# A change to a kernel

A Trainium2 kernel in raw Bass. Each change is traced through the code before it is run; then its result is given, and at the end why.

## The inputs

From the reference program:

~~~python
kernel_name = 'mk_xattn_seq_d2_seqx_r8_2ecdf2'
~~~

The reference program's inputs, by name, type and shape:

~~~text
x: float32 [64, 128, 128]
ctx_1024: float32 [64, 77, 128]
mask_Bx1xSxS2_ff0: float32 [64, 1, 128, 77]
mask_1x1xSxS2_ff0: float32 [1, 1, 128, 77]
mask_1xSxS2_bk1: bool [1, 128, 77]
L0_xattn_ln1_w: float32 [128]
L0_xattn_ln2_w: float32 [128]
L0_xattn_Wq: float32 [128, 1024]
L0_xattn_Wk: float32 [128, 256]
L0_xattn_Wv: float32 [128, 256]
L0_xattn_Wo: float32 [1024, 128]
L0_xattn_Wgate: float32 [128, 512]
L0_xattn_Wup: float32 [128, 512]
L0_xattn_Wdown: float32 [512, 128]
L1_xattn_position_encoding: float32 [1, 512, 128]
L1_xattn_content_bias: float32 [16, 64]
L1_xattn_position_bias: float32 [16, 64]
L1_xattn_segment_encoding: float32 [2, 16, 64]
L1_xattn_segment_bias: float32 [16, 64]
L1_xattn_Wq: float32 [128, 16, 64]
L1_xattn_Wk: float32 [128, 16, 64]
L1_xattn_Wv: float32 [128, 16, 64]
L1_xattn_Wr: float32 [128, 16, 64]
L1_xattn_Wo: float32 [128, 16, 64]
L1_xattn_ln1_gamma: float32 [128]
L1_xattn_ln1_beta: float32 [128]
L1_xattn_W1: float32 [128, 512]
L1_xattn_b1: float32 [512]
L1_xattn_W2: float32 [512, 128]
L1_xattn_b2: float32 [128]
L1_xattn_ln2_gamma: float32 [128]
L1_xattn_ln2_beta: float32 [128]
~~~

## The kernel

This version passes the check below. Parts that the changes do not touch are left out, as marked.

~~~python
from contextlib import ExitStack
import concourse.bass as bass
from concourse import mybir
F32 = mybir.dt.float32
U8 = mybir.dt.uint8
ALU = mybir.AluOpType
ACT = mybir.ActivationFunctionType
AX = mybir.AxisListType
B, S, C, H = 64, 128, 77, 128
NH, D = 16, 64
CC = NH // 2
GKV = 4
FF = 512
FC = FF // 128
J = S + C - 1
CW1 = C + 1
BANKS = [(0, 6), (6, 11), (11, 16)]
# ... lines 18 to 21 left out
EPS0, EPS1 = 1e-6, 1e-12
def at_least(eng, sem, value):
    if isinstance(value, int) and value <= 0:
        return
    eng.wait_ge(sem, value)
def upto_last(count):
    return min(count, B) if isinstance(count, int) else count
# ... lines 29 to 33 left out
        sp.nop(nofuse=True)
def by_pairs(eng, first, end, step):
    with eng.Fori(first // 2, end // 2) as half:
        for k in range(2):
            step(2 * half + (first % 2 + k), (first + k) % 2)
def active(b):
    return not isinstance(b, int) or 0 <= b < B
def steady_and_last(eng, step):
    for t in range(3):
        step(t, t % 2)
    by_pairs(eng, 3, B - 3, step)
    for t in range(B - 3, B + 2):
        step(t, t % 2)
def bcast_mid(ap, n):
    return ap.unsqueeze(1).to_broadcast([ap.shape[0], n, ap.shape[1]])
def bcast_last(ap, n):
    return ap.unsqueeze(2).to_broadcast([ap.shape[0], ap.shape[1], n])
def layer0(nc, d, x1T, ident, ps, halfneg):
    with ExitStack() as ctx:
        def sb(name, shape, dt=F32):
            return ctx.enter_context(nc.sbuf_tensor("l0_" + name, shape, dt))
# ... lines 55 to 58 left out
        wo = sb("wo", [128, CC, H])
# ... lines 60 to 64 left out
        XC = [sb(f"XC{p}", [128, 2, H]) for p in range(2)]
        XT = [sb(f"XT{p}", [128, S]) for p in range(2)]
        CT = [sb(f"CT{p}", [128, C]) for p in range(2)]
# ... lines 68 to 72 left out
        rstd = [sb(f"rstd{p}", [128, 2]) for p in range(2)]
# ... lines 74 to 76 left out
        VA = [sb(f"VA{p}", [C, GKV, D]) for p in range(2)]
# ... lines 78 to 82 left out
        P = sb("P", [128, NH, C])
        MX = sb("MX", [128, NH])
        PT = sb("PT", [C, NH, S])
        RS = sb("RS", [128, NH])
        AT = sb("AT", [128, CC, S])
# ... lines 88 to 96 left out
        HT = sb("HT", [128, FC, S])
# ... lines 98 to 107 left out
        s_ready, s_masked, s_max, s_centred, p_ready = (sem(n) for n in ("s_ready", "s_masked", "s_max", "s_centred", "p_ready"))
        pt_ready, pt_out = sem("pt_ready"), sem("pt_out")
        sum_ready, sum_inv, p_normed = sem("sum_ready"), sem("sum_inv"), sem("p_normed")
        pv_ready, at_out, wo_ready, xp_ready = sem("pv_ready"), sem("at_out"), sem("wo_ready"), sem("xp_ready")
# ... lines 112 to 117 left out
        def _(sp):
            def load(b, p):
                dma_after(sp, squared, b - 1)
                dma_after(sp, q_ready, 2 * (b - 1))
                dma_after(sp, kv_ready, b - 1)
                sp.dma_start(XC[p][:, 0, :], d["x"][b, :, :]).then_inc(x_in[p], 16)
                sp.dma_start(XC[p][0:C, 1, :], d["ctx"][b, :, :]).then_inc(x_in[p], 16)
                sp.dma_start(XT[p][:, :], d["xT"][b, :, :]).then_inc(x_in[p], 16)
                sp.dma_start(CT[p][:, :], d["ctxT"][:, b, :]).then_inc(x_in[p], 16)
# ... lines 127 to 154 left out
        def _(pe):
# ... lines 156 to 172 left out
            def weigh_values(m, p, k):
                pe.wait_ge(pt_out, 4 * m + 2 + 2 * k)
                for u in range(2):
                    g = 2 * k + u
                    mm = nc.tensor.matmul(ps[64 * u:64 * u + 64, 6 + k, :], VA[p][:, g, :],
                                          PT[:, 4 * g:4 * g + 4, :].rearrange("c n q -> c (n q)"), start=True, stop=True)
                mm.then_inc(pv_ready, 1)
# ... lines 180 to 191 left out
            def scores(f):
# ... lines 193 to 201 left out
            def project_out(m):
                pe.wait_ge(at_out, 2 * (m + 1))
                at_least(pe, hnt_out, m)
                for c in range(CC):
                    mm = nc.tensor.matmul(ps[:, 5, 0:H], AT[:, c, :], wo[:, c, :], start=(c == 0), stop=(c == CC - 1))
                mm.then_inc(wo_ready, 1)
            def transpose_normed(e):
                pe.wait_ge(hn_ready, e + 1)
                nc.tensor.transpose(ps[:, 5, 0:S], HN[:, :], ident[:, :]).then_inc(hnt_ready, 1)
# ... lines 211 to 217 left out
            def up(e):
                for k in range(FC):
                    mm = nc.tensor.matmul(ps[:, 4, k * S:(k + 1) * S], wgu[:, FF + k * 128:FF + (k + 1) * 128], HNT[:, :],
                                          start=True, stop=True)
                mm.then_inc(up_ready, 1)
            def down(e, p):
                pe.wait_ge(ht_ready, e + 1)
                for k in range(FC):
                    nc.tensor.matmul(ps[:, 3, 0:S], wd[:, k, :], HT[:, k, :], start=(k == 0), stop=False)
                nc.tensor.matmul(ps[:, 3, 0:S], XP[p][:, :], ident[:, :], start=False, stop=True).then_inc(down_ready, 1)
# ... lines 228 to 261 left out
        def _(act):
            def probs_evict(m):
                at_least(act, pv_ready, 2 * m)
                for g, bank in enumerate((6, 7, 0, 1)):
                    act.wait_ge(pt_ready, 4 * m + g + 1)
                    nc.scalar.copy(PT[:, 4 * g:4 * g + 4, :], ps[0:C, bank, :].rearrange("c (n q) -> c n q", n=4)).then_inc(pt_out, 1)
            def attn_evict(m):
                at_least(act, wo_ready, m)
                for k in range(2):
                    act.wait_ge(pv_ready, 2 * m + k + 1)
                    nc.scalar.copy(AT[:, 4 * k:4 * k + 4, :], ps[:, 6 + k, :].rearrange("c (n q) -> c n q", n=4)).then_inc(at_out, 1)
# ... lines 273 to 282 left out
            def normed_evict(e):
                act.wait_ge(hnt_ready, e + 1)
                at_least(act, up_ready, e)
                nc.scalar.copy(HNT[:, :], ps[:, 5, 0:S]).then_inc(hnt_out, 1)
# ... lines 287 to 290 left out
            def exps(f, k):
                act.wait_ge(s_centred, 2 * f + k + 1)
                nc.scalar.activation(P[:, 8 * k:8 * k + 8, :], P[:, 8 * k:8 * k + 8, :], ACT.Exp).then_inc(p_ready, 1)
# ... lines 294 to 333 left out
        def _(dve):
# ... lines 335 to 347 left out
            def normalise(f):
# ... lines 349 to 410 left out
            for p in range(2):
                last = nc.vector.memset(XC[p][:, :, :], 0.0)
# ... lines 413 to 423 left out
            nc.vector.tensor_scalar(wd[:, :, :], wd[:, :, :], 0.5, None, ALU.mult).then_inc(w_scaled, 1)
            steady_and_last(dve, step)
        @block.gpsimd
        def _(pool):
            def centre(f):
                for k in range(2):
                    pool.wait_ge(s_max, 2 * f + k + 1)
                    nc.gpsimd.tensor_tensor(P[:, 8 * k:8 * k + 8, :], P[:, 8 * k:8 * k + 8, :],
                                            bcast_last(MX[:, 8 * k:8 * k + 8], C), ALU.subtract).then_inc(s_centred, 1)
            def rope_cos(f):
                pool.wait_ge(q_out, 2 * (f + 1))
                at_least(pool, qt_ready, 2 * f)
                nc.gpsimd.tensor_tensor(QA[:, :, :], QE[:, :].rearrange("p (n d) -> p n d", d=D), bcast_mid(rope_q[:, 0:D], NH),
                                        ALU.mult).then_inc(q_cos, 1)
            def rope_sum(f):
                pool.wait_ge(q_cos, f + 1)
                pool.wait_ge(q_sin, f + 1)
                nc.gpsimd.tensor_tensor(QA[:, :, :], QA[:, :, :], QB[:, :, :], ALU.add).then_inc(q_roped, 1)
            def rope_keys(f):
# ... lines 443 to 451 left out
                nc.gpsimd.tensor_tensor(kb[:, :, h:], k[:, :, 0:h], bcast_mid(rope_k[:, D + h:], GKV), ALU.mult).then_inc(k_parts, 1)
                pool.wait_ge(k_parts, f + 1)
                nc.gpsimd.tensor_tensor(KA[:, :], KA[:, :], KB[:, :], ALU.add).then_inc(k_roped, 1)
            def rstd_x(f, p):
# ... lines 456 to 458 left out
                nc.gpsimd.tensor_tensor(rstd[p][:, :], ms[:, :], halfneg[:, 0:2], ALU.pow).then_inc(rstd_ready, 1)
# ... lines 460 to 480 left out
def prepare1(nc, d, t, ident, ones, ps):
    MT, GM, WT, U, DW, DC, ctxT = t["MT"], t["GM"], t["WT"], t["U"], t["DW"], t["DC"], t["ctxT"]
    with ExitStack() as ctx:
        def sb(name, shape, dt=F32):
            return ctx.enter_context(nc.sbuf_tensor("pr_" + name, shape, dt))
# ... lines 486 to 511 left out
        def _(pe):
# ... lines 513 to 527 left out
            pe.wait_ge(r_out, 2 * CC)
# ... lines 529 to 574 left out
        def _(dve):
            dve.wait_ge(w_in, 96)
            nc.vector.memset(U[:, :, :], 0.0).then_inc(dse_out, 0 + 1)
            nc.vector.tensor_tensor(dse[:, :], se1, se0, ALU.subtract).then_inc(small_out, 1)
            dve.wait_ge(small_out, 1)
            nc.vector.tensor_tensor(pr[:, 0, :], sbias, se0, ALU.mult)
            nc.vector.tensor_tensor(pr[:, 1, :], sbias, dse[:, :], ALU.mult).then_inc(small_out, 1)
            for c in range(CC):
                dve.wait_ge(r_ready, c + 1)
                nc.vector.tensor_scalar(rS[:, c, :], ps[:, c, 0:J], se0[:, c:c + 1], None, ALU.add).then_inc(rs_out, 1)
                nc.vector.tensor_copy(rT[:, c, :], ps[:, c, 0:J]).then_inc(r_out, 1)
            for c in range(CC):
                dve.wait_ge(r_out, c + 1)
                nc.vector.tensor_scalar(rT[:, c, :], rT[:, c, :], pb[:, c:c + 1], None, ALU.mult).then_inc(r_out, 1)
            s = 0
            for table in (GM, WT):
                for n in range(NH):
                    dve.wait_ge(step_ready, s + 1)
                    nc.vector.tensor_scalar(table[:, n, :], ps[:, s % 8, 0:J], SCALE, None, ALU.mult).then_inc(step_out, 1)
                    s += 1
            for g in range(4):
                dve.wait_ge(step_ready, s + 1)
                first = 8 * (g // 2) + g % 2
                nc.vector.tensor_scalar(MT[:, first:first + 7:2, :], ps[:, s % 8, :].rearrange("p (n h) -> p n h", n=4), SCALE, None,
                                        ALU.mult).then_inc(step_out, 1)
                s += 1
            for table in (cw, DW):
                for u in range(2):
                    dve.wait_ge(step_ready, s + 1)
                    nc.vector.tensor_scalar(table[:, u:NH:2], ps[:, s % 8, 0:CC], SCALE, None, ALU.mult).then_inc(step_out, 1)
                    s += 1
            for u in range(2):
                dve.wait_ge(step_ready, s + 1)
                nc.vector.tensor_scalar(bc[:, u:NH:2], ps[:, s % 8, 0:CC], SCALE, None, ALU.mult)
                nc.vector.tensor_scalar(DC[:, u:NH:2], ps[:, s % 8, CC:2 * CC], SCALE, None, ALU.mult).then_inc(step_out, 1)
                s += 1
            dve.wait_ge(step_out, s)
            nc.vector.tensor_tensor(WT[:, :, :], WT[:, :, :], bcast_last(bc[:, :], J), ALU.add).then_inc(consts, 1)
# ... lines 613 to 619 left out
def position_terms(nc, t, bd, x1T, ps):
    GM, WT, U = t["GM"], t["WT"], t["U"]
    with ExitStack() as ctx:
        def sb(name, shape, dt=F32):
            return ctx.enter_context(nc.sbuf_tensor("pt_" + name, shape, dt))
# ... lines 625 to 629 left out
        stored = [sem(f"stored{p}") for p in range(2)]
        block = ctx.enter_context(nc.Block())
        def loop(eng, step):
            step(0, 0)
            step(1, 1)
            by_pairs(eng, 2, S // 2, step)
        @block.scalar
        def _(act):
            def step(k, p):
                at_least(act, g_ready, 3 * (k - 1))
                nc.scalar.copy(xq[p][:, :, :], x1T[:, :, bass.ds(2 * k, 2)].rearrange("p b s -> p s b")).then_inc(xq_ready, 1)
            loop(act, step)
        @block.tensor
        def _(pe):
            def step(k, p):
                pe.wait_ge(xq_ready, k + 1)
                at_least(pe, w_added, 3 * (k - 1))
                for g, (a, z) in enumerate(BANKS):
                    nc.tensor.matmul(ps[:, 3 * p + g, 0:(z - a) * CW1], xq[p][:, :, :].rearrange("p s b -> p (s b)"),
                                     GM[:, a:z, bass.ds(S - 2 - 2 * k, CW1)], start=True, stop=True).then_inc(g_ready, 1)
            loop(pe, step)
        @block.vector
        def _(dve):
            def step(k, p):
                at_least(dve, stored[p], 16 * (k - p))
                for g, (a, z) in enumerate(BANKS):
                    dve.wait_ge(g_ready, 3 * k + g + 1)
                    nc.vector.tensor_tensor(ev[p][:, a:z, :], ps[:, 3 * p + g, 0:(z - a) * CW1].rearrange("p (n c) -> p n c", c=CW1),
                                            WT[:, a:z, bass.ds(S - 2 - 2 * k, CW1)], ALU.add).then_inc(w_added, 1)
            loop(dve, step)
        @block.gpsimd
        def _(pool):
            def step(k, p):
                pool.wait_ge(w_added, 3 * k + 3)
                nc.gpsimd.tensor_tensor(ev[p][:, :, :], ev[p][:, :, :], U[:, :, :], ALU.add).then_inc(u_added, 1)
            loop(pool, step)
        @block.sync
        def _(sp):
            def step(k, p):
                dma_after(sp, u_added, k + 1)
                for s in range(2):
                    sp.dma_start(bd[:, 2 * k + s, :], ev[p][64 * s:64 * s + 64, :, :].rearrange("b n c -> b (n c)")).then_inc(stored[p], 16)
            loop(sp, step)
            for p in range(2):
                sp.wait_ge(stored[p], 32 * (S // 4))
def layer1(nc, d, t, bd, out, x1T, ident, ps, halfneg):
    MT, DW, DC, ctxT = t["MT"], t["DW"], t["DC"], t["ctxT"]
    with ExitStack() as ctx:
        def sb(name, shape, dt=F32):
            return ctx.enter_context(nc.sbuf_tensor("l1_" + name, shape, dt))
        def sem(name):
            return ctx.enter_context(nc.semaphore("l1_" + name))
        wv = sb("wv", [128, NH * D])
        wo = sb("wo", [128, CC, H])
        w1 = sb("w1", [128, FF])
        w2 = sb("w2", [128, FC, H])
        b1 = sb("b1", [128, FC])
        rows = sb("rows", [128, 5, H])
        seg8 = sb("seg8", [128, C], U8)
        seg = sb("seg", [128, C])
        nm = sb("nm", [128, C])
        XT = [sb(f"XT{p}", [128, S]) for p in range(2)]
        CT = [sb(f"CT{p}", [128, C]) for p in range(2)]
        BD = [sb(f"BD{p}", [128, NH, CW1]) for p in range(2)]
        DS = sb("DS", [128, NH])
        T = sb("T", [128, NH, C])
        Z = sb("Z", [128, NH, 2, C])
        X1 = [sb(f"X1{p}", [128, H]) for p in range(2)]
        VA = [sb(f"VA{p}", [C, NH, D]) for p in range(2)]
        P = sb("P", [128, NH, C])
        MX = sb("MX", [128, NH])
        PT = sb("PT", [C, NH, S])
        RS = sb("RS", [128, NH])
        AT = sb("AT", [128, CC, S])
        Y = sb("Y", [128, 2, H])
        st = sb("st", [128, 2, 6])
        mv = sb("mv", [128, 2, 2])
        ve = sb("ve", [128, 2])
# ... lines 708 to 714 stand in the diff
        w_in = sem("w_in")
# ... lines 716 to 726 stand in the diff
            def load(b, p):
                dma_after(sp, e["t_ready"], b - 1)
                v = bd[b, :, :].rearrange("(k s) e -> s k e", s=2)
                for s in range(2):
                    w = NH * CW1 - 1
                    sp.dma_start(BD[p][s:128:2, :, :].rearrange("q n c -> q (n c)")[:, 0:w], v[s, :, 1 - s:1 - s + w]).then_inc(bd_in[p], 16)
            load(0, 0)
            load(1, 1)
            for tile, n in ((wv, "wv1"), (w1, "w1"), (b1, "b1"), (seg8, "seg"), (nm, "cmask")):
                sp.dma_start(tile[:, :], d[n]).then_inc(w_in, 16)
# ... lines 737 to 766 stand in the diff
                    at_least(pe, e["s_added"], 3 * f)
                for k in range(3):
                    if part == 1:
                        pe.wait_ge(e["z_out"], 3 * f + k + 1)
                    a, z = Z_HEADS[3 * part + k]
                    for n in range(a, z):
                        w = 2 * C
# ... lines 774 to 817 stand in the diff
                else:
                    pe.wait_ge(e["s_added"], 3 * f)
# ... lines 820 to 878 stand in the diff
                if part == 0:
                    at_least(act, e["s_ready"], 3 * f)
                for k in range(3 * part, 3 * part + 3):
                    a, z = Z_HEADS[k]
                    act.wait_ge(e["z_ready"], 3 * f + k + 1)
# ... lines 884 to 898 stand in the diff
                for k in range(FC):
                    last = nc.scalar.activation(HT[:, k, :], ps[:, 6, k * S:(k + 1) * S], ACT.Relu, bias=b1[:, k:k + 1])
                last.then_inc(e["ht_out"], 1)
            def values_evict(f, p):
# ... lines 903 to 972 stand in the diff
                nc.vector.tensor_tensor(T[:, :, :], T[:, :, :], BD[p][:, :, 0:C], ALU.add).then_inc(e["t_ready"], 1)
            def add_max(f):
                at_least(dve, e["pt_ready"], 4 * f)
                at_least(dve, e["s_centred"], 3 * f)
                dve.wait_ge(e["t_ready"], f + 1)
                for k, (a, z) in enumerate(BANKS):
                    dve.wait_ge(e["s_ready"], 3 * f + k + 1)
                    nc.vector.tensor_tensor(P[:, a:z, :], ps[:, k, 0:(z - a) * C].rearrange("p (n c) -> p n c", c=C),
# ... lines 981 to 1048 stand in the diff
                    nc.gpsimd.tensor_tensor(P[:, a:z, :], P[:, a:z, :], bcast_last(MX[:, a:z], C), ALU.subtract) \
                        .then_inc(e["s_centred"], 1)
            def segments(f):
# ... lines 1052 to 1089 stand in the diff
            return ctx.enter_context(nc.sbuf_tensor(name, shape, dt))
        ps = ctx.enter_context(nc.psum_tensor("ps", [128, 8, BANK], F32))
        bd = nc.dram_tensor("bd_scratch", [B, S, NH * CW1], F32, kind="Internal").ap()
        ident = sb("ident", [128, 128])
        ones = sb("ones", [128, 128])
        halfneg = sb("halfneg", [128, 2])
        x1T = sb("x1T", [128, B, S])
        c_in = ctx.enter_context(nc.semaphore("c_in"))
        with nc.Block() as block:
            @block.sync
            def _(sp):
                sp.dma_start(ident[:, :], d["ident"]).then_inc(c_in, 16)
                sp.wait_ge(c_in, 16)
            @block.vector
            def _(dve):
                nc.vector.memset(ones[:, :], 1.0)
                nc.vector.memset(halfneg[:, :], -0.5)
        layer0(nc, d, x1T, ident, ps, halfneg)
        t = {"MT": sb("MT", [128, NH, H]), "DW": sb("DW", [128, NH]), "DC": sb("DC", [128, NH]), "ctxT": sb("ctxT", [128, B, C])}
        with nc.sbuf_tensor("GM", [128, NH, J], F32) as GM, nc.sbuf_tensor("WT", [128, NH, J], F32) as WT, \
                nc.sbuf_tensor("U", [128, NH, CW1], F32) as U:
            t.update(GM=GM, WT=WT, U=U)
            prepare1(nc, d, t, ident, ones, ps)
            position_terms(nc, t, bd, x1T, ps)
        layer1(nc, d, t, bd, out, x1T, ident, ps, halfneg)
def layouts(i):
# ... lines 1116 to 1124 left out
    d["mask"] = a["mask_Bx1xSxS2_ff0"].reshape(B, S, C)
    d["cmask"] = a["mask_1x1xSxS2_ff0"].reshape(S, C)
    d["seg"] = a["mask_1xSxS2_bk1"].reshape(S, C)
    d["wq0"] = a[L0 + "Wq"].reshape(H, NH, D)[:, order].reshape(H, NH * D)
    d["wkv0"] = np.concatenate([a[L0 + "Wk"], a[L0 + "Wv"]], axis=1)
    d["wo0"] = a[L0 + "Wo"].reshape(NH, D, H)[order].reshape(CC, 128, H).transpose(1, 0, 2)
    d["wgu"] = np.concatenate([a[L0 + "Wgate"], a[L0 + "Wup"]], axis=1)
    d["wd"] = a[L0 + "Wdown"].reshape(FC, 128, H).transpose(1, 0, 2)
    d["lns"] = np.stack([a[L0 + "ln1_w"], a[L0 + "ln2_w"]], axis=1)
    d["wqT"] = a[L1 + "Wq"].reshape(H, CC, 128).transpose(2, 1, 0)
    d["wkT"] = a[L1 + "Wk"].reshape(H, CC, 128).transpose(2, 1, 0)
    d["wr1"] = a[L1 + "Wr"].reshape(H, NH * D)
# ... lines 1137 to 1139 left out
    d["small"] = np.stack([s.reshape(CC, 128).T for s in small], axis=1)
    d["wv1"] = a[L1 + "Wv"].reshape(H, NH * D)
    d["wo1"] = a[L1 + "Wo"].reshape(H, CC, 128).transpose(2, 1, 0)
    d["w1"] = a[L1 + "W1"]
    d["w2"] = a[L1 + "W2"].reshape(FC, 128, H).transpose(1, 0, 2)
    d["b1"] = a[L1 + "b1"].reshape(FC, 128).T
    d["rows"] = np.stack([a[L1 + n] for n in ("ln1_gamma", "ln1_beta", "b2", "ln2_gamma", "ln2_beta")])
    inv = (1.0 / 10000.0 ** (np.arange(0, D, 2, dtype=np.float32) / np.float32(D))).astype(np.float32)
    ang = np.arange(S, dtype=np.float32)[:, None] * inv[None, :]
# ... lines 1149 to 1151 left out
    d["ident"] = np.eye(128, dtype=np.float32)
    return {k: np.ascontiguousarray(v) for k, v in d.items()}
def kernel(**inputs):
# ... lines 1155 to 1162 left out
    out = nc.dram_tensor("out_0_dram", (B, S, H), F32, kind="ExternalOutput").ap()
# ... lines 1164 to 1166 left out
~~~

## The check

Each version is built for the chip and then run in the instruction-level simulator with its race detector on. The run must end, and the outputs must be finite and agree with the reference within bounds. A version can fail by a data race, a semaphore race, a deadlock, NaN or inf, wrong values, a read of memory that it has not written, or a refusal by the build. The simulator fills memory that was never written with NaN and refuses most reads of bytes that still belong to an earlier tile.

## Change 1, to the kernel above

~~~diff
--- before.py
+++ after.py
@@ -708,7 +708,7 @@
         rs = sb("rs", [128, 2])
         NRM = sb("NRM", [128, 2, H])
         Z1 = sb("Z1", [128, H])
-        ZB = sb("ZB", [128, H])
+        ZB = [sb(f"ZB{p}", [128, H]) for p in range(2)]
         ZT = sb("ZT", [128, S])
         HT = sb("HT", [128, FC, S])
         OUT = [sb(f"OUT{p}", [128, H]) for p in range(2)]
@@ -716,11 +716,12 @@
         bd_in = [sem(f"bd_in{p}") for p in range(2)]
         stored = [sem(f"stored{p}") for p in range(2)]
         names = ("seg_ready xt_ready dd_ready ds_ready t_seg bd_masked t_ready z_ready z_out v_ready v_out s_ready s_added s_max "
-                 "s_centred p_ready pt_ready pt_out pt_out_v sum_ready sum_inv p_normed pv_ready at_out wo_ready "
+                 "s_centred p_ready pt_ready pt_out sum_ready sum_inv p_normed pv_ready at_out wo_ready "
                  "y_ready stat1 var1 rstd1 nrm1 z1_ready zb_ready zt_ready zt_out h_ready ht_out down_ready "
                  "w_ready stat2 var2 rstd2 nrm2 out_ready").split()
         e = {n: sem(n) for n in names}
         NW = 8
+        ONE, MLP, ROW, SEG = slice(0, 128), slice(128, 256), slice(256, 384), slice(384, 384 + NH)
         block = ctx.enter_context(nc.Block())
         @block.sync
         def _(sp):
@@ -737,30 +738,29 @@
             sp.dma_start(wo[:, :, :], d["wo1"]).then_inc(w_in, 16)
             sp.dma_start(w2[:, :, :], d["w2"]).then_inc(w_in, 16)
             sp.dma_start(rows[:, :, :], d["rows"].partition_broadcast(128)).then_inc(w_in, 16)
-            def step(b, p):
-                load(b, p)
-                store(b - 3, 1 - p)
             def store(b, p):
                 dma_after(sp, e["out_ready"], b + 1)
                 sp.dma_start(out[b, :, :], OUT[p][:, :]).then_inc(stored[p], 16)
-            load(2, 0)
-            by_pairs(sp, 3, B - 1, step)
-            step(B - 1, 1)
-            store(B - 3, 1)
-            store(B - 2, 0)
-            store(B - 1, 1)
+            def step(b, p):
+                load(b, p)
+                store(b - 5, 1 - p)
+            for b in range(2, 5):
+                load(b, b % 2)
+            step(5, 1)
+            by_pairs(sp, 6, B, step)
+            for b in range(B - 5, B):
+                store(b, b % 2)
             for p in range(2):
                 sp.wait_ge(stored[p], 16 * (B // 2))
         @block.tensor
         def _(pe):
-            def rows_and_segments(f, p, rows_of=True, more=True):
-                if rows_of:
-                    at_least(pe, e["pt_out_v"], f)
-                    at_least(pe, e["v_out"], 2 * f + 2)
-                    mm = nc.tensor.transpose(ps[:, 7, 128:256], XT[p][:, :], ident[:, :])
-                if more:
+            def rows_and_segments(f, p):
+                at_least(pe, e["ds_ready"], f + 1)
+                if active(f):
+                    mm = nc.tensor.transpose(ps[:, 7, ROW], XT[p][:, :], ident[:, :])
+                if active(f + 1):
                     pe.wait_ge(e["xt_ready"], f + 2)
-                    mm = nc.tensor.matmul(ps[:, 7, 0:NH], XT[1 - p][:, :], DW[:, :], start=True, stop=True)
+                    mm = nc.tensor.matmul(ps[:, 7, SEG], XT[1 - p][:, :], DW[:, :], start=True, stop=True)
                 mm.then_inc(e["dd_ready"], 1)
             def fold_context(f, part):
                 if part == 0:
@@ -774,44 +774,6 @@
                         mm = nc.tensor.matmul(ps[:, k, (n - a) * w:(n - a + 1) * w], MT[:, n, :],
                                               ctxT[:, bass.ds(f, 2), :].rearrange("p b c -> p (b c)"), start=True, stop=True)
                     mm.then_inc(e["z_ready"], 1)
-            def transpose_probs(m, groups):
-                if groups[0] == 0:
-                    at_least(pe, e["at_out"], 2 * m)
-                    at_least(pe, e["w_ready"], m - 1)
-                for g in groups:
-                    bank = (3, 4, 5, 7)[g]
-                    pe.wait_ge(e["p_normed"], 3 * m + min(g + 1, 3))
-                    if g >= 2:
-                        pe.wait_ge(e["v_out"], min(2 * m + g + 1, 2 * B) if isinstance(m, int) else 2 * m + g + 1)
-                    if g == 3:
-                        pe.wait_ge(e["ds_ready"], m + 2)
-                    for n in range(4 * g, 4 * g + 4):
-                        mm = nc.tensor.transpose(ps[0:C, bank, (n % 4) * S:(n % 4 + 1) * S], P[:, n, :], ident[:, :])
-                    mm.then_inc(e["pt_ready"], 1)
-            def transpose_normed(b):
-                pe.wait_ge(e["z1_ready"], b + 1)
-                nc.tensor.transpose(ps[:, 6, 0:S], Z1[:, :], ident[:, :]).then_inc(e["zt_ready"], 1)
-            def up(b):
-                pe.wait_ge(e["zt_out"], b + 1)
-                for k in range(FC):
-                    mm = nc.tensor.matmul(ps[:, 6, k * S:(k + 1) * S], w1[:, k * 128:(k + 1) * 128], ZT[:, :], start=True, stop=True)
-                mm.then_inc(e["h_ready"], 1)
-            def weigh_values(m, p, k):
-                pe.wait_ge(e["pt_out"], 3 * m + 2 + k)
-                if k == 1:
-                    pe.wait_ge(e["pt_out_v"], m + 1)
-                for c in range(4 * k, 4 * k + 4):
-                    for u in range(2):
-                        mm = nc.tensor.matmul(ps[64 * u:64 * u + 64, 3 + k, (c % 4) * S:(c % 4 + 1) * S], VA[p][:, 2 * c + u, :],
-                                              PT[:, 2 * c + u, :], start=True, stop=True)
-                mm.then_inc(e["pv_ready"], 1)
-            def values(f, p):
-                at_least(pe, e["w_ready"], f - 2)
-                at_least(pe, e["pt_out"], 3 * (f - 1))
-                pe.wait_ge(e["ds_ready"], f + 1)
-                for k, bank in enumerate((5, 7)):
-                    nc.tensor.matmul(ps[0:C, bank, :], CT[p][:, :], wv[:, k * 512:(k + 1) * 512], start=True, stop=True) \
-                        .then_inc(e["v_ready"], 1)
             def scores(f, p):
                 if p == 0:
                     pe.wait_ge(e["z_out"], 3 * f + 6)
@@ -820,59 +782,83 @@
                 for k, (a, z) in enumerate(BANKS):
                     nc.tensor.matmul(ps[:, k, 0:(z - a) * C], XT[p][:, :], Z[:, a:z, p, :],
                                      start=True, stop=True).then_inc(e["s_ready"], 1)
+            def values(f, p):
+                at_least(pe, e["at_out"], 2 * f)
+                for k in range(2):
+                    nc.tensor.matmul(ps[0:C, 4 + k, :], CT[p][:, :], wv[:, k * 512:(k + 1) * 512], start=True, stop=True) \
+                        .then_inc(e["v_ready"], 1)
+            def transpose_probs(m):
+                for g, bank in enumerate((3, 4, 5, 3)):
+                    pe.wait_ge(e["p_normed"], 3 * m + min(g + 1, 3))
+                    if g == 1:
+                        pe.wait_ge(e["v_out"], 2 * (m + 1))
+                    if g == 3:
+                        pe.wait_ge(e["pt_out"], 4 * m + 1)
+                    for n in range(4 * g, 4 * g + 4):
+                        mm = nc.tensor.transpose(ps[0:C, bank, (n % 4) * S:(n % 4 + 1) * S], P[:, n, :], ident[:, :])
+                    mm.then_inc(e["pt_ready"], 1)
+            def weigh_values(m, p, k):
+                pe.wait_ge(e["pt_out"], 4 * m + 2 + 2 * k)
+                for c in range(4 * k, 4 * k + 4):
+                    for u in range(2):
+                        mm = nc.tensor.matmul(ps[64 * u:64 * u + 64, 4 + k, (c % 4) * S:(c % 4 + 1) * S], VA[p][:, 2 * c + u, :],
+                                              PT[:, 2 * c + u, :], start=True, stop=True)
+                mm.then_inc(e["pv_ready"], 1)
+            def project_out(m):
+                pe.wait_ge(e["at_out"], 2 * (m + 1))
+                at_least(pe, e["zt_out"], m)
+                for c in range(CC):
+                    mm = nc.tensor.matmul(ps[:, 7, ONE], AT[:, c, :], wo[:, c, :], start=(c == 0), stop=(c == CC - 1))
+                mm.then_inc(e["wo_ready"], 1)
+            def transpose_normed(b):
+                pe.wait_ge(e["z1_ready"], b + 1)
+                nc.tensor.transpose(ps[:, 7, ONE], Z1[:, :], ident[:, :]).then_inc(e["zt_ready"], 1)
+            def up(b):
+                pe.wait_ge(e["zt_out"], b + 1)
+                at_least(pe, e["ht_out"], b)
+                for k in range(FC):
+                    mm = nc.tensor.matmul(ps[:, 6, k * S:(k + 1) * S], w1[:, k * 128:(k + 1) * 128], ZT[:, :], start=True, stop=True)
+                mm.then_inc(e["h_ready"], 1)
             def down(b):
                 pe.wait_ge(e["ht_out"], b + 1)
                 at_least(pe, e["w_ready"], b)
                 for k in range(FC):
-                    mm = nc.tensor.matmul(ps[:, 5, 0:H], HT[:, k, :], w2[:, k, :], start=(k == 0), stop=(k == FC - 1))
+                    mm = nc.tensor.matmul(ps[:, 7, MLP], HT[:, k, :], w2[:, k, :], start=(k == 0), stop=(k == FC - 1))
                 mm.then_inc(e["down_ready"], 1)
-            def project_out(m, p):
-                pe.wait_ge(e["at_out"], 2 * (m + 1))
-                for c in range(CC):
-                    mm = nc.tensor.matmul(ps[:, 6, 0:H], AT[:, c, :], wo[:, c, :], start=(c == 0), stop=(c == CC - 1))
-                mm.then_inc(e["wo_ready"], 1)
-            def step(t, p, front=True, mid=True, end=True, more=True):
-                if front:
+            def step(t, p):
+                if active(t):
+                    transpose_probs(t)
+                if p == 1 and active(t + 1):
+                    fold_context(t + 1, 1)
+                if active(t):
+                    weigh_values(t, p, 0)
+                    weigh_values(t, p, 1)
+                if active(t - 1):
+                    transpose_normed(t - 1)
+                if active(t - 2):
+                    down(t - 2)
+                if active(t + 1):
+                    scores(t + 1, 1 - p)
+                if active(t + 1) or active(t + 2):
+                    rows_and_segments(t + 1, 1 - p)
+                if active(t - 1):
+                    up(t - 1)
+                if active(t + 1):
                     values(t + 1, 1 - p)
-                    if p == 1:
-                        fold_context(t + 1, 0)
-                if mid:
-                    transpose_probs(t, (0, 1, 2))
-                if end:
-                    transpose_normed(t - 1)
-                if mid:
-                    transpose_probs(t, (3,))
-                if front and p == 1:
-                    fold_context(t + 1, 1)
-                if mid:
-                    weigh_values(t, p, 0)
-                if end:
-                    up(t - 1)
-                if mid:
-                    weigh_values(t, p, 1)
-                if front:
-                    scores(t + 1, 1 - p)
-                    rows_and_segments(t + 1, 1 - p, more=more)
-                if end:
-                    down(t - 1)
-                if mid:
-                    project_out(t, p)
+                if active(t):
+                    project_out(t)
+                if p == 0 and active(t + 2):
+                    fold_context(t + 2, 0)
             pe.wait_ge(w_in, 16 * NW)
-            rows_and_segments(-1, 1, rows_of=False)
-            step(-1, 1, mid=False, end=False)
-            step(0, 0, end=False)
-            step(1, 1)
-            step(2, 0)
-            by_pairs(pe, 3, B - 3, step)
-            step(B - 3, 1)
-            step(B - 2, 0, more=False)
-            step(B - 1, 1, front=False)
-            step(B, 0, front=False, mid=False)
+            for t in range(-3, 0):
+                step(t, t % 2)
+            steady_and_last(pe, step)
         @block.scalar
         def _(act):
             def fetch(f, p):
                 if not isinstance(f, int) or f >= 2:
                     act.wait_ge(e["dd_ready"], f)
+                    act.wait_ge(e["v_ready"], 2 * (f - 1))
                 nc.scalar.copy(XT[p][:, :], x1T[:, f, :])
                 nc.scalar.copy(CT[p][:, :], ctxT[:, f, :]).then_inc(e["xt_ready"], 1)
             def fold_evict(f, part):
@@ -884,15 +870,23 @@
                     nc.scalar.copy(Z[:, a:z, :, :].rearrange("p n b c -> p (n b c)"), ps[:, k % 3, 0:(z - a) * 2 * C]) \
                         .then_inc(e["z_out"], 1)
             def probs_evict(m):
-                for g, bank in enumerate((3, 4, 5)):
+                at_least(act, e["pv_ready"], 2 * m)
+                for g, bank in enumerate((3, 4, 5, 3)):
                     act.wait_ge(e["pt_ready"], 4 * m + g + 1)
-                    if g == 0:
-                        at_least(act, e["pv_ready"], 2 * m)
                     nc.scalar.copy(PT[:, 4 * g:4 * g + 4, :], ps[0:C, bank, :].rearrange("c (n q) -> c n q", n=4)).then_inc(e["pt_out"], 1)
+            def attn_evict(m):
+                at_least(act, e["wo_ready"], m)
+                for k in range(2):
+                    act.wait_ge(e["pv_ready"], 2 * m + k + 1)
+                    nc.scalar.copy(AT[:, 4 * k:4 * k + 4, :], ps[:, 4 + k, :].rearrange("c (n q) -> c n q", n=4)).then_inc(e["at_out"], 1)
             def normed_evict(b):
                 act.wait_ge(e["zt_ready"], b + 1)
                 at_least(act, e["h_ready"], b)
-                nc.scalar.copy(ZT[:, :], ps[:, 6, 0:S]).then_inc(e["zt_out"], 1)
+                nc.scalar.copy(ZT[:, :], ps[:, 7, ONE]).then_inc(e["zt_out"], 1)
+            def exps(f):
+                for k, (a, z) in enumerate(BANKS):
+                    act.wait_ge(e["s_centred"], 3 * f + k + 1)
+                    nc.scalar.activation(P[:, a:z, :], P[:, a:z, :], ACT.Exp).then_inc(e["p_ready"], 1)
             def relu(b):
                 act.wait_ge(e["h_ready"], b + 1)
                 at_least(act, e["down_ready"], b)
@@ -903,70 +897,32 @@
                 at_least(act, e["pv_ready"], 2 * (f - 1))
                 for k in range(2):
                     act.wait_ge(e["v_ready"], 2 * f + k + 1)
-                    nc.scalar.copy(VA[p][:, 8 * k:8 * k + 8, :], ps[0:C, 5 + 2 * k, :].rearrange("c (n d) -> c n d", d=D)).then_inc(e["v_out"], 1)
-            def exps(f):
-                for k, (a, z) in enumerate(BANKS):
-                    act.wait_ge(e["s_centred"], 3 * f + k + 1)
-                    nc.scalar.activation(P[:, a:z, :], P[:, a:z, :], ACT.Exp).then_inc(e["p_ready"], 1)
-            def attn_evict(m):
-                at_least(act, e["wo_ready"], m)
-                for k in range(2):
-                    act.wait_ge(e["pv_ready"], 2 * m + k + 1)
-                    nc.scalar.copy(AT[:, 4 * k:4 * k + 4, :], ps[:, 3 + k, :].rearrange("c (n q) -> c n q", n=4)).then_inc(e["at_out"], 1)
-            def step(t, p, front=True, mid=True, end=True, more=True):
-                if front and more:
-                    fetch(t + 2, p)
-                if front:
+                    nc.scalar.copy(VA[p][:, 8 * k:8 * k + 8, :], ps[0:C, 4 + k, :].rearrange("c (n d) -> c n d", d=D)).then_inc(e["v_out"], 1)
+            def step(t, p):
+                if active(t):
+                    probs_evict(t)
+                if p == 1 and active(t + 1):
+                    fold_evict(t + 1, 1)
+                if active(t):
+                    attn_evict(t)
+                if active(t - 1):
+                    normed_evict(t - 1)
+                if active(t + 1):
+                    exps(t + 1)
+                if active(t - 1):
+                    relu(t - 1)
+                if active(t + 1):
                     values_evict(t + 1, 1 - p)
-                    if p == 1:
-                        fold_evict(t + 1, 0)
-                if mid:
-                    probs_evict(t)
-                if front and p == 1:
-                    fold_evict(t + 1, 1)
-                if end:
-                    normed_evict(t - 1)
-                    relu(t - 1)
-                if mid:
-                    attn_evict(t)
-                if front:
-                    exps(t + 1)
+                if active(t + 3):
+                    fetch(t + 3, 1 - p)
+                if p == 0 and active(t + 2):
+                    fold_evict(t + 2, 0)
             act.wait_ge(w_in, 16 * NW)
-            fetch(0, 0)
-            step(-1, 1, mid=False, end=False)
-            step(0, 0, end=False)
-            step(1, 1)
-            step(2, 0)
-            by_pairs(act, 3, B - 3, step)
-            step(B - 3, 1)
-            step(B - 2, 0, more=False)
-            step(B - 1, 1, front=False)
-            step(B, 0, front=False, mid=False)
+            for t in range(-3, 0):
+                step(t, t % 2)
+            steady_and_last(act, step)
         @block.vector
         def _(dve):
-            def rows_and_segments(f, p, rows_of=True, more=True):
-                dve.wait_ge(e["dd_ready"], f + 2)
-                if more:
-                    at_least(dve, e["t_seg"], f + 1)
-                    last = nc.vector.tensor_tensor(DS[:, :], ps[:, 7, 0:NH], DC[:, :], ALU.add)
-                if rows_of:
-                    at_least(dve, e["y_ready"], f - 1)
-                    last = nc.vector.tensor_copy(X1[p][:, :], ps[:, 7, 128:256])
-                last.then_inc(e["ds_ready"], 1)
-            def probs_evict(m):
-                dve.wait_ge(e["pt_ready"], 4 * (m + 1))
-                at_least(dve, e["pv_ready"], 2 * m)
-                nc.vector.tensor_copy(PT[:, 12:16, :], ps[0:C, 7, :].rearrange("c (n q) -> c n q", n=4)).then_inc(e["pt_out_v"], 1)
-            def normalise(f):
-                for k, (a, z) in enumerate(BANKS):
-                    dve.wait_ge(e["p_ready"], 3 * f + k + 1)
-                    at_least(dve, e["p_normed"], 3 * f)
-                    nc.vector.tensor_reduce(RS[:, a:z], P[:, a:z, :], AX.X, ALU.add).then_inc(e["sum_ready"], 1)
-                    dve.wait_ge(e["sum_ready"], 3 * f + k + 1)
-                    nc.vector.reciprocal(RS[:, a:z], RS[:, a:z]).then_inc(e["sum_inv"], 1)
-                    dve.wait_ge(e["sum_inv"], 3 * f + k + 1)
-                    nc.vector.tensor_tensor(P[:, a:z, :], P[:, a:z, :], bcast_last(RS[:, a:z], C), ALU.mult) \
-                        .then_inc(e["p_normed"], 1)
             def add_positions(f, p):
                 dve.wait_ge(e["t_seg"], f + 1)
                 dve.wait_ge(e["bd_masked"], f + 1)
@@ -981,68 +937,83 @@
                                             T[:, a:z, :], ALU.add).then_inc(e["s_added"], 1)
                     dve.wait_ge(e["s_added"], 3 * f + k + 1)
                     nc.vector.tensor_reduce(MX[:, a:z], P[:, a:z, :], AX.X, ALU.max).then_inc(e["s_max"], 1)
-            def layer_norm(k, b, source_ready, outp, done, scale_row, shift_row):
-                stat, var, rstd, nrm = (e[n + str(k + 1)] for n in ("stat", "var", "rstd", "nrm"))
-                dve.wait_ge(source_ready, b + 1)
-                at_least(dve, stat, 2 * b)
-                nc.vector.bn_stats(st[:, k, :], Y[:, k, :]).then_inc(stat, 1)
-                dve.wait_ge(stat, 2 * b + 1)
-                dve.nop(nofuse=True)
-                nc.vector.bn_aggr(mv[:, k, :], st[:, k, :]).then_inc(stat, 1)
-                dve.wait_ge(stat, 2 * b + 2)
-                nc.vector.tensor_scalar(ve[:, k:k + 1], mv[:, k, 1:2], EPS1, None, ALU.add).then_inc(var, 1)
-                nc.vector.scalar_tensor_tensor(NRM[:, k, :], Y[:, k, :], mv[:, k, 0:1], rows[:, scale_row, :],
-                                               ALU.subtract, ALU.mult).then_inc(nrm, 1)
-                dve.wait_ge(nrm, b + 1)
-                dve.wait_ge(rstd, b + 1)
-                nc.vector.scalar_tensor_tensor(outp, NRM[:, k, :], rs[:, k:k + 1], rows[:, shift_row, :],
-                                               ALU.mult, ALU.add).then_inc(done, 1)
-            def norm1(m, p):
-                dve.wait_ge(e["wo_ready"], m + 1)
-                nc.vector.tensor_tensor(Y[:, 0, :], ps[:, 6, 0:H], X1[p][:, :], ALU.add).then_inc(e["y_ready"], 1)
-                at_least(dve, e["zt_ready"], m)
-                at_least(dve, e["zb_ready"], m)
-                layer_norm(0, m, e["y_ready"], Z1[:, :], e["z1_ready"], 0, 1)
-            def mlp_residual(b):
+            def rows_and_segments(f, p):
+                dve.wait_ge(e["dd_ready"], f + 2)
+                if active(f + 1):
+                    at_least(dve, e["t_seg"], f + 1)
+                    last = nc.vector.tensor_tensor(DS[:, :], ps[:, 7, SEG], DC[:, :], ALU.add)
+                if active(f):
+                    at_least(dve, e["y_ready"], f - 1)
+                    last = nc.vector.tensor_copy(X1[p][:, :], ps[:, 7, ROW])
+                last.then_inc(e["ds_ready"], 1)
+            def normalise(f):
+                for k, (a, z) in enumerate(BANKS):
+                    dve.wait_ge(e["p_ready"], 3 * f + k + 1)
+                    at_least(dve, e["p_normed"], 3 * f)
+                    nc.vector.tensor_reduce(RS[:, a:z], P[:, a:z, :], AX.X, ALU.add).then_inc(e["sum_ready"], 1)
+                    dve.wait_ge(e["sum_ready"], 3 * f + k + 1)
+                    nc.vector.reciprocal(RS[:, a:z], RS[:, a:z]).then_inc(e["sum_inv"], 1)
+                    dve.wait_ge(e["sum_inv"], 3 * f + k + 1)
+                    nc.vector.tensor_tensor(P[:, a:z, :], P[:, a:z, :], bcast_last(RS[:, a:z], C), ALU.mult) \
+                        .then_inc(e["p_normed"], 1)
+            def mlp_residual(b, p):
                 dve.wait_ge(e["down_ready"], b + 1)
                 dve.wait_ge(e["zb_ready"], b + 1)
-                nc.vector.tensor_tensor(Y[:, 1, :], ps[:, 5, 0:H], ZB[:, :], ALU.add).then_inc(e["w_ready"], 1)
-            def norm2(b, p):
-                at_least(dve, stored[p], 8 * (b - p))
-                layer_norm(1, b, e["w_ready"], OUT[p][:, :], e["out_ready"], 3, 4)
-            def step(t, p, front=True, mid=True, end=True, more=True):
-                if mid:
-                    probs_evict(t)
-                if front:
-                    add_positions(t + 1, 1 - p)
+                nc.vector.tensor_tensor(Y[:, 1, :], ps[:, 7, MLP], ZB[p][:, :], ALU.add).then_inc(e["w_ready"], 1)
+            def attn_residual(m, p):
+                dve.wait_ge(e["wo_ready"], m + 1)
+                nc.vector.tensor_tensor(Y[:, 0, :], ps[:, 7, ONE], X1[p][:, :], ALU.add).then_inc(e["y_ready"], 1)
+            def norms(m, p):
+                which = [(k, b) for k, b in ((0, m), (1, m - 2)) if active(b)]
+                stat, var, rstd, nrm = ([e[f"{n}{k + 1}"] for k in range(2)] for n in ("stat", "var", "rstd", "nrm"))
+                for k, b in which:
+                    dve.wait_ge((e["y_ready"], e["w_ready"])[k], b + 1)
+                    at_least(dve, stat[k], 2 * b)
+                    nc.vector.bn_stats(st[:, k, :], Y[:, k, :]).then_inc(stat[k], 1)
+                for k, b in which:
+                    dve.wait_ge(stat[k], 2 * b + 1)
+                    dve.nop(nofuse=True)
+                    nc.vector.bn_aggr(mv[:, k, :], st[:, k, :]).then_inc(stat[k], 1)
+                for k, b in which:
+                    dve.wait_ge(stat[k], 2 * b + 2)
+                    nc.vector.tensor_scalar(ve[:, k:k + 1], mv[:, k, 1:2], EPS1, None, ALU.add).then_inc(var[k], 1)
+                for k, b in which:
+                    nc.vector.scalar_tensor_tensor(NRM[:, k, :], Y[:, k, :], mv[:, k, 0:1], rows[:, 3 * k, :],
+                                                   ALU.subtract, ALU.mult).then_inc(nrm[k], 1)
+                for k, b in which:
+                    if k == 0:
+                        at_least(dve, e["zt_ready"], b)
+                        at_least(dve, e["zb_ready"], b)
+                        to, done = Z1, e["z1_ready"]
+                    else:
+                        at_least(dve, stored[p], 8 * (b - p))
+                        to, done = OUT[p], e["out_ready"]
+                    dve.wait_ge(nrm[k], b + 1)
+                    dve.wait_ge(rstd[k], b + 1)
+                    nc.vector.scalar_tensor_tensor(to[:, :], NRM[:, k, :], rs[:, k:k + 1], rows[:, 3 * k + 1, :],
+                                                   ALU.mult, ALU.add).then_inc(done, 1)
+            def step(t, p):
+                if active(t + 1):
                     add_max(t + 1)
-                if end:
-                    mlp_residual(t - 1)
-                if front:
-                    rows_and_segments(t + 1, 1 - p, more=more)
+                if active(t + 1) or active(t + 2):
+                    rows_and_segments(t + 1, 1 - p)
+                if active(t - 2):
+                    mlp_residual(t - 2, p)
+                if active(t + 1):
                     normalise(t + 1)
-                if mid:
-                    norm1(t, p)
-                if end:
-                    norm2(t - 1, 1 - p)
+                if active(t):
+                    attn_residual(t, p)
+                norms(t, p)
+                if active(t + 2):
+                    add_positions(t + 2, p)
             dve.wait_ge(w_in, 16 * NW)
             nc.vector.tensor_copy(seg[:, :], seg8[:, :])
             nc.vector.tensor_scalar(nm[:, :], nm[:, :], -1e30, None, ALU.mult).then_inc(e["seg_ready"], 1)
-            rows_and_segments(-1, 1, rows_of=False)
-            step(-1, 1, mid=False, end=False)
-            step(0, 0, end=False)
-            step(1, 1)
-            step(2, 0)
-            by_pairs(dve, 3, B - 3, step)
-            step(B - 3, 1)
-            step(B - 2, 0, more=False)
-            step(B - 1, 1, front=False)
-            step(B, 0, front=False, mid=False)
+            for t in range(-3, 0):
+                step(t, t % 2)
+            steady_and_last(dve, step)
         @block.gpsimd
         def _(pool):
-            def masked_positions(f, p):
-                pool.wait_ge(bd_in[p], 16 * (f - p) + 32)
-                nc.gpsimd.tensor_tensor(BD[p][:, :, 0:C], BD[p][:, :, 0:C], bcast_mid(nm[:, :], NH), ALU.add).then_inc(e["bd_masked"], 1)
             def centre(f):
                 for k, (a, z) in enumerate(BANKS):
                     pool.wait_ge(e["s_max"], 3 * f + k + 1)
@@ -1052,38 +1023,34 @@
                 pool.wait_ge(e["ds_ready"], f + 1)
                 at_least(pool, e["s_added"], 3 * f)
                 nc.gpsimd.tensor_tensor(T[:, :, :], bcast_mid(seg[:, :], NH), bcast_last(DS[:, :], C), ALU.mult).then_inc(e["t_seg"], 1)
+            def masked_positions(f, p):
+                pool.wait_ge(bd_in[p], 16 * (f - p) + 32)
+                nc.gpsimd.tensor_tensor(BD[p][:, :, 0:C], BD[p][:, :, 0:C], bcast_mid(nm[:, :], NH), ALU.add).then_inc(e["bd_masked"], 1)
             def rstd(k, b):
                 pool.wait_ge(e[f"var{k + 1}"], b + 1)
                 nc.gpsimd.tensor_tensor(rs[:, k:k + 1], ve[:, k:k + 1], halfneg[:, 0:1], ALU.pow).then_inc(e[f"rstd{k + 1}"], 1)
-            def residual_bias(m):
+            def residual_bias(m, p):
                 pool.wait_ge(e["z1_ready"], m + 1)
-                at_least(pool, e["w_ready"], m)
-                nc.gpsimd.tensor_tensor(ZB[:, :], Z1[:, :], rows[:, 2, :], ALU.add).then_inc(e["zb_ready"], 1)
-            def step(t, p, front=True, mid=True, end=True, more=True):
-                if front:
+                at_least(pool, e["w_ready"], m - 1)
+                nc.gpsimd.tensor_tensor(ZB[p][:, :], Z1[:, :], rows[:, 2, :], ALU.add).then_inc(e["zb_ready"], 1)
+            def step(t, p):
+                if active(t + 1):
                     centre(t + 1)
-                if mid:
+                if active(t + 2):
+                    segments(t + 2)
+                if active(t):
                     rstd(0, t)
-                if end:
-                    rstd(1, t - 1)
-                if mid:
-                    residual_bias(t)
-                if front and more:
-                    masked_positions(t + 2, p)
-                    segments(t + 2)
+                if active(t - 2):
+                    rstd(1, t - 2)
+                if active(t):
+                    residual_bias(t, p)
+                if active(t + 3):
+                    masked_positions(t + 3, 1 - p)
             pool.wait_ge(w_in, 16 * NW)
             pool.wait_ge(e["seg_ready"], 1)
-            masked_positions(0, 0)
-            segments(0)
-            step(-1, 1, mid=False, end=False)
-            step(0, 0, end=False)
-            step(1, 1)
-            step(2, 0)
-            by_pairs(pool, 3, B - 3, step)
-            step(B - 3, 1)
-            step(B - 2, 0, more=False)
-            step(B - 1, 1, front=False)
-            step(B, 0, front=False, mid=False)
+            for t in range(-3, 0):
+                step(t, t % 2)
+            steady_and_last(pool, step)
 def build(nc, d, out):
     with ExitStack() as ctx:
         def sb(name, shape, dt=F32):
~~~

### Trace

1. Hunks in order.
   - `ZB` becomes two tiles, `pt_out_v` goes, and the slices ONE, MLP, ROW and SEG are defined, all inside bank 7.
   - sync: `store` lags `load` by 5.
   - tensor: transposed probabilities use banks 3, 4, 5, 3; values and weighted values use 4 and 5; `up` uses 6; `project_out` and `transpose_normed` use 7 ONE; `down` uses 7 MLP; rows and segments use 7 ROW and SEG. `down` lags by two steps.
   - scalar: evicts all four probability groups, and prefetches with `fetch(t+3)`.
   - vector: `norms` interleaves norm 1 of `m` with norm 2 of `m-2`; `add_positions` moves to `t+2`.
   - gpsimd: `segments(t+2)`, `masked_positions(t+3)`, two-tile `ZB`.

2. Trip ranges. `steady_and_last` runs 0..2, then pairs 3..60, then 61..65, after -3..-1. Norm 2 and `down` reach b=63 at t=65. Sync: loads 0..4 come first, `step(5,1)` stores 0, `by_pairs(6,64)` stores 1..58, and the tail stores 59..63. Each parity receives 32 stores, which is 512 = 16*(B//2). The counts close.

3. Does the start deadlock? Scalar t=-3 runs `fetch(0,0)`. Tensor t=-2 waits `xt_ready` 1 and gives `dd_ready` 1; vector writes DS and gives `ds_ready` 1; gpsimd `segments(0)` follows, then `add_positions(0)`. At t=-1 tensor `rows_and_segments(0,0)` needs `xt_ready` 2, which `fetch(1,1)` gave at t=-2. `fetch(2,0)` needs `dd_ready` 2 and `v_ready` 2, both from tensor t=-1. The chain advances.

4. Are XT and CT overwritten early? `fetch(f)` waits `dd_ready` f, meaning `rows_and_segments(f-2)`, issued after `scores(f-2)` on the in-order matmul stream. `v_ready` 2*(f-1) covers `values(f-2)` reading CT. At f=3 these are 3 and 4. Both tiles are free by then.

5. Banks 3 to 5 with `pt_out_v` gone. `transpose_probs` g=3 reuses bank 3 after `pt_out` 4m+1. `weigh_values` waits 4m+2 for bank 4 and 4m+4 for bank 5, where g=2 gave 4m+3. `values(t+1)` waits `at_out` 2(t+1), and g=1 waits `v_out` 2(m+1). Next trip's bank 3 is covered by the 4m+4 already awaited. PT is guarded by `pv_ready` 2m. Whole banks are ordered here.

6. Banks 0 to 2. `fold_context(t+2,0)` waits `s_added` 3f; for f=2 that is 6, after `add_max(1)`. Scores for odd f wait 3f, and for even f wait `z_out` 3f+6. `fold_evict` part 0 waits `s_ready` 3f before replacing Z. These are ordered.

7. T, DS, BD. `segments(t+2)` waits `ds_ready` t+3 and `s_added` 3(t+2), both met by vector step t before its `norms`. Vector's DS write waits `t_seg` t+2 from the previous step. `load(b)` waits `t_ready` b-1, which is `add_positions(b-2)`. For f=2, `bd_in` is 16*2+32 = 64, two loads of two DMAs.

8. ZB, Z1, OUT. `residual_bias(m,p)` waits `w_ready` m-1, that is `mlp_residual(m-2)`, the last reader of the same parity. `mlp_residual(t-2,p)` reads that parity. Z1 is guarded by `zt_ready` and `zb_ready`. OUT waits 8*(b-p): b=2 gives 16, one store; `store(0)` sits behind `load(5)`, which needs `t_ready` 4 from vector step 1, so there is no cycle.

9. Statistics. Each k keeps its `stat`, `var`, `rstd` and `nrm` counts: two stat increments per b, one of each other. `ve` is reused only after the prior `rstd` wait, and NRM only after the next `stat` waits. These are scalar and vector operations with legal operands.

10. Bank 7, by bytes. ONE: `project_out(m)` waits `zt_out` m; `transpose_normed(b)` waits `z1_ready`, after the vector read of ONE. MLP: `down(b)` waits `w_ready` b. ROW and SEG: `ds_ready` f+1. No byte is overwritten unread. Each accumulation group is issued without another group in its midst, so the written bits stay sound.

11. Bank 7, by bank. The Trainium skill's PSUM page says that two engines in one bank and quadrant at once collide even at disjoint columns, and that guarding must go by bank and quadrant. Is the scalar read of ONE ordered with `down`? At t=5 tensor issues `transpose_normed(4)`, giving `zt_ready` 5, then `down(3)` into MLP. `down(3)` waits `ht_out` 4 and `w_ready` 3, both produced in step 4. Scalar `normed_evict(4)` reads `ps[:, 7, ONE]` after `zt_ready` 5. Tensor first waits for its `zt_out` 5 in `up(4)`, after `down(3)`, scores and `rows_and_segments(6)`. So `down(3)` and the scalar read have no order; all 128 partitions are touched by both.

12. A second pair. After `rows_and_segments(6)` on tensor, vector reads SEG and ROW, then `mlp_residual(3)` reads MLP. Tensor goes on to `up(4)`, `values(6)` and `project_out(5)` into ONE. Their waits are `zt_out` 5, `ht_out` 4 and `at_out` 12, then `at_out` 12 and `zt_out` 5. None names `ds_ready` 8 or `w_ready` 4. Vector may still be in `add_max(6)`, its three adds and three reductions, so these reads can meet the `project_out` writes. Nothing orders this pair either.

13. Does the removed layout have this overlap? There `project_out` and `transpose_normed` lived in bank 6, `down` in 5, rows in 7, with `ds_ready`, `v_out` and `w_ready` between uses. The packing of independent streams in one bank is new.

14. Weighing. Byte-level dependencies, counts and the drain all hold. What stays open in bank 7 includes tensor writes against scalar and vector reads of other columns, unordered from the first trips (`project_out(0)` against `rows_and_segments(1)`, then `down(0)` against `normed_evict(1)`). The forecast is a PSUM bank conflict, reported as a data race. The doubt is whether the detector judges such pairs by bank or only by bytes; by bytes alone the version would pass.

Verdict before the run: it fails with a data race (chance of passing: 36 in 100).

### Result

The version failed with a data race.

~~~text
PsumBankConflict: PSUM bank conflict (core 0): DVE READ(ps) and the earlier PE WRITE(ps) both use PSUM bank 7, partitions 0-31, and nothing orders them: the earlier instruction is PE instruction #5053 and engine DVE is only synchronized with PE instructions through #5043.
Prior Instruction I-3171 :  PE Matmult out=[dt.float32@ps_set+3584:[[4096, 128], [1, 128]]] in=[dt.float32@l1_wo_set+896:[[1024, 128], [1, 128]], dt.float32@l1_AT_set+896:[[1024, 128], [1, 128]]] start_tensor_calc=False stop_tensor_calc=True tile_size=(128, 128) tile_position=(0, 0)  update:S[l1_wo_ready]++1
Current Instruction I-4357 : DVE TensorTensor wait:S[l1_t_seg]>=2 out=[dt.float32@l1_DS_set:[[16, 128], [1, 16]]] in=[dt.float32@ps_set+3968:[[4096, 128], [1, 16]], dt.float32@DC_set:[[16, 128], [1, 16]]] op=AluOpType.add 
~~~

## Trying a fix

Step 12 found this pair: `project_out(0)` ends in I-3171 at offset 3584 (ONE), while I-4357, waiting `t_seg` 2, reads 3968 (SEG) in `rows_and_segments(1)`. `project_out` needs `ds_ready` and `w_ready`; step 11's pair needs `zt_out` straight after the transpose.

~~~diff
--- before.py
+++ after.py
@@ -808,4 +808,6 @@
                 pe.wait_ge(e["at_out"], 2 * (m + 1))
                 at_least(pe, e["zt_out"], m)
+                pe.wait_ge(e["ds_ready"], upto_last(m + 2) + 1)
+                at_least(pe, e["w_ready"], m - 1)
                 for c in range(CC):
                     mm = nc.tensor.matmul(ps[:, 7, ONE], AT[:, c, :], wo[:, c, :], start=(c == 0), stop=(c == CC - 1))
@@ -814,4 +816,5 @@
                 pe.wait_ge(e["z1_ready"], b + 1)
                 nc.tensor.transpose(ps[:, 7, ONE], Z1[:, :], ident[:, :]).then_inc(e["zt_ready"], 1)
+                pe.wait_ge(e["zt_out"], b + 1)
             def up(b):
                 pe.wait_ge(e["zt_out"], b + 1)
~~~

Every tensor write to bank 7 now follows the earlier reads there, and the scalar read is ordered against the vector reads too. `ds_ready` ends at 65, which the clamp respects for m = 63; `w_ready` asks for at most 62. All awaited producers depend only on tensor work issued earlier, so no cycle appears. The main risk is a second fault hidden by the first, since the rest of the rewrite is untested past step 0. Chance of passing: 87 in 100.

The patched version passed the check.

The run confirms that the three waits satisfy the check, which reports no further fault; the patched version was not run on a chip. It cures the fault and keeps the packed layout of bank 7. It gives up overlap: `down` waits for the scalar copy into `ZT`, and `project_out` for the vector reads in `rows_and_segments` and `mlp_residual`. No run tested either hunk alone, so the wait after the transpose is supported by the code only.

## Why change 1 failed

Disjoint columns do not order two engines. The check judges by bank and partitions, and the Trainium skill's PSUM page says to guard by bank and quadrant.

Before the change, `project_out` wrote bank 6 and the rows and segments used bank 7, so this pair never shared a bank. In the packed layout `at_least` also drops the `zt_out` wait at value 0, which left `project_out(0)` with `at_out` 2 alone. For larger m that wait is kept, but it follows a scalar copy and does not order the pair either.

A chip would be harmed if the two accesses met: that page measures `PSUM_COLLISION` and wrong reads for overlapping accesses even at disjoint columns. No chip run is shown.

The trace in hindsight. The forecast was right. Steps 12 and 14 decided it: step 14's `project_out(0)` against `rows_and_segments(1)` is the reported pair.

Step 9 is false where it says "These are scalar and vector operations". The norm chain runs on vector, and its power on Pool, `nc.gpsimd.tensor_tensor(rs[:, k:k + 1], ...`. Nothing rested on it.

The result settles step 14's doubt: the detector judges these accesses by bank, not by bytes. Step 11's second fault, `down` against `normed_evict`, is real by the code but was not reported by the failing run. The patched version lacks it, since `transpose_normed` now ends with a wait for `zt_out` b+1, ahead of `down` and `rows_and_segments`. Step 7's load order and the stores in step 8 relied on `dma_after`, whose waits are in left-out lines.

To carry over. When independent streams are packed into column slices of one PSUM bank, check that any two accesses to the same bank and quadrant by different engines are ordered one way or the other, whatever their columns. This holds for tensor writes against scalar and vector accesses, and for scalar against vector reads as well.
